# A change to a kernel

A Trainium2 kernel in raw Bass. Each change is traced through the code before it is run; then its result is given, and at the end why.

## The inputs

The reference program's inputs, by name, type and shape:

~~~text
x: float32 [8, 256, 128]
ctx_1024: float32 [8, 256, 128]
g_xattn: float32 [1]
g_ffn: float32 [1]
L0_xattn_Wq: float32 [128, 128]
L0_xattn_bq: float32 [128]
L0_xattn_Wk: float32 [128, 128]
L0_xattn_bk: float32 [128]
L0_xattn_Wv: float32 [128, 128]
L0_xattn_bv: float32 [128]
L0_xattn_Wo: float32 [128, 128]
L0_xattn_bo: float32 [128]
L0_ffn_wg: float32 [128, 8]
L0_ffn_W: float32 [8, 128, 128]
L0_ffn_b: float32 [8, 128]
~~~

## The kernel

This version passes the check below. Parts that the changes do not touch are left out, as marked.

~~~python
from contextlib import ExitStack
import concourse.bass as bass
from concourse import mybir
ALU = mybir.AluOpType
ACT = mybir.ActivationFunctionType
AX = mybir.AxisListType
F32 = mybir.dt.float32
BF16 = mybir.dt.bfloat16
P = 128
NB = 8
SEQ = 256
D = 128
H = 16
HD = D // H
TILES = SEQ // P
PAIRS = H // 2
HALF = PAIRS // 2
EXPERTS = 8
CAPACITY = NB * SEQ // EXPERTS
SLOTS = 6
HROWS = SLOTS * HD
QROWS = 2 * HROWS
KROWS = QROWS + 2
UNITS = 16
SCALE = float(HD) ** -0.5
EPS = 1e-5
BIAS_ROWS = 3 * 32
VALUES_AT = (5, 10, 14)
EXPERT_AT = (7, 9, 11, 13)
DMA = 16
def build(nc, x, ctx_in, g_xattn, g_ffn, Wq, bq, Wk, bk, Wv, bv, Wo, bo, wg, W, b_exp, out):
    es = ExitStack()
    with es:
        def sb(name, shape, dt=F32):
            return es.enter_context(nc.sbuf_tensor(name, shape, dt))
        def bank(name):
            return es.enter_context(nc.psum_tensor(name, [P, 512], F32))
        def sem(name):
            return es.enter_context(nc.semaphore(name))
        q_scr = [nc.dram_tensor(f"q_scr{i}", (SLOTS, P, SEQ), BF16, kind="Internal").ap() for i in range(2)]
        k_scr = [nc.dram_tensor(f"k_scr{i}", (SLOTS, P, SEQ), BF16, kind="Internal").ap() for i in range(2)]
        ident = sb("ident", [P, P])
        identb = sb("identb", [P, P], BF16)
        before = sb("before", [P, P], BF16)
# ... lines 45 to 75 left out
        frontT = [sb(f"frontT{i}", [P, 2, SEQ]) for i in range(2)]
        qk = sb("qk", [P, 2, SEQ])
        parts = sb("parts", [P, 3, 2, SEQ], BF16)
        rest = sb("rest", [P, 2, SEQ])
        qz = [sb(f"qz{i}", [P, 2, 2, HALF, SEQ], BF16) for i in range(2)]
        kst = [sb(f"kst{i}", [P, PAIRS, SEQ], BF16) for i in range(2)]
        vaug = [sb(f"vaug{i}", [P, TILES, H, 32]) for i in range(2)]
# ... lines 83 to 115 left out
        base = sb("base", [P, TILES, D])
        res = sb("res", [P, NB * TILES, D])
        peak_ps = [bank("peak_ps0"), bank("peak_ps1")]
        st_ps = [bank("st_ps0"), bank("st_ps1")]
        o_ps = bank("o_ps")
        front_ps = bank("front_ps")
        post_ps = bank("post_ps")
        y_ps = bank("y_ps")
        front_b = front_ps[:, :].bitcast(BF16)
        x_in, c_in = [sem("x_in0"), sem("x_in1")], [sem("c_in0"), sem("c_in1")]
# ... lines 126 to 132 left out
        frontT_mm, frontT_ready = sem("frontT_mm"), sem("frontT_ready")
        qk_mm, qk_ready = sem("qk_mm"), sem("qk_ready")
        part1_ready, rest_ready = sem("part1_ready"), sem("rest_ready")
        part2_ready, part3_ready = sem("part2_ready"), sem("part3_ready")
        v_mm, v_ready = sem("v_mm"), sem("v_ready")
        peak_mm, peak_read = sem("peak_mm"), sem("peak_read")
# ... lines 139 to 143 left out
        attnT_mm, attnT_ready, proj_mm = sem("attnT_mm"), sem("attnT_ready"), sem("proj_mm")
        xres_ready, x2_ready = sem("xres_ready"), sem("x2_ready")
        var2_ready, rstd2_ready, x2n_ready = sem("var2_ready"), sem("rstd2_ready"), sem("x2n_ready")
        x2T_mm, x2T_ready, logit_mm = sem("x2T_mm"), sem("x2T_ready"), sem("logit_mm")
        lsub_ready, lexp_ready, chosen_ready = sem("lsub_ready"), sem("lexp_ready"), sem("chosen_ready")
        gate_ready, loc_mm, kept_ready, share_ready = sem("gate_ready"), sem("loc_mm"), sem("kept_ready"), sem("share_ready")
        keptb_ready = sem("keptb_ready")
        keptT_mm, keptT_ready = sem("keptT_mm"), sem("keptT_ready")
        bias_mm, base_ready, y_mm, scaled_ready = sem("bias_mm"), sem("base_ready"), sem("y_mm"), sem("scaled_ready")
        folded, first_half = sem("folded"), sem("first_half")
        res_ready = sem("res_ready")
        stat1_done, mv1_done = sem("stat1_done"), sem("mv1_done")
        stat2_done, mv2_done = sem("stat2_done"), sem("mv2_done")
        lmax_done, score_done, smax_done = sem("lmax_done"), sem("score_done"), sem("smax_done")
        lsum_done, lrec_done, counts_done = sem("lsum_done"), sem("lrec_done"), sem("counts_done")
        tail = sem("tail")
        wqk_in, wvo_in, we_in, small_in = sem("wqk_in"), sem("wvo_in"), sem("we_in"), sem("small_in")
        bias_in, bexp_in, be_cleared = sem("bias_in"), sem("bexp_in"), sem("be_cleared")
        be_split, be_ready = sem("be_split"), sem("be_ready")
        ident_ready, const_ready, cleared, framed = sem("ident_ready"), sem("const_ready"), sem("cleared"), sem("framed")
        drawn = sem("drawn")
        wT_mm, wT_ready, weT_mm, weT_ready, tg_ready, gbo_ready = (
            sem("wT_mm"), sem("wT_ready"), sem("weT_mm"), sem("weT_ready"), sem("tg_ready"), sem("gbo_ready"))
        def wait(eng, s, batch, k=1, per=1, unit=1):
            if isinstance(batch, int):
                count = min(batch * per + k, NB * per)
                if count > 0:
                    eng.wait_ge(s, count * unit)
            else:
                eng.wait_ge(s, batch * (per * unit) + k * unit)
        def live(batch):
            return not isinstance(batch, int) or 0 <= batch < NB
        def front_of(n, cur, two):
            if isinstance(n, int) and n == -1:
                return 2, 0, 1
            if isinstance(n, int) and (n == 0 or not live(n + 2)):
                return None, None, None
            return n + 2, cur, two + 1
        def y_bank(batch, r):
            return (peak_ps + st_ps)[r] if isinstance(batch, int) and batch >= NB - 2 else y_ps
        def rows(ap, tile):
            return ap[:, bass.ds(tile, TILES), :]
        def tile_of(eng, batch):
            return batch * TILES if isinstance(batch, int) else eng.snap(batch * TILES)
        def steps(eng, step):
            for n in range(-2, 2):
                step(n, n % 2, n // 2)
            with eng.Fori(1, NB // 2 - 1) as two:
                step(two * 2, 0, two)
                step(two * 2 + 1, 1, two)
            for n in range(NB - 2, NB + 2):
                step(n, n % 2, n // 2)
        block = es.enter_context(nc.Block())
        @block.sync
        def _(sp):
            x_rows = x.rearrange("b (t p) d -> p (b t) d", p=P)
            c_rows = ctx_in.rearrange("b (t p) d -> p (b t) d", p=P)
            def load_first():
                sp.dma_start(xin[0][:], rows(x_rows, 0)).then_inc(x_in[0], DMA)
                sp.dma_start(cin[0][:], rows(c_rows, 0)).then_inc(c_in[0], DMA)
                for col, vector in ((bq_col, bq), (bk_col, bk)):
                    sp.dma_start(col[:], vector.rearrange("(p r d) -> r d p", r=2, d=HD),
                                 allow_slow_non_contiguous=True).then_inc(bias_in, DMA)
                sp.dma_start(xin[1][:], rows(x_rows, TILES)).then_inc(x_in[1], DMA)
                sp.dma_start(cin[1][:], rows(c_rows, TILES)).then_inc(c_in[1], DMA)
                sp.dma_start(w_raw[:, 2], Wv).then_inc(wvo_in, DMA)
                sp.dma_start(w_raw[:, 3], Wo).then_inc(wvo_in, DMA)
                sp.dma_start(we_raw[:], W.rearrange("e f h -> f e h")).then_inc(we_in, DMA)
                sp.dma_start(gates[:, 0:1], g_xattn.unsqueeze(0).broadcast_to([P, 1])).then_inc(small_in, DMA)
                sp.dma_start(gates[:, 1:2], g_ffn.unsqueeze(0).broadcast_to([P, 1])).then_inc(small_in, DMA)
                sp.dma_start(bv_row[:], bv.unsqueeze(0).broadcast_to([P, D])).then_inc(small_in, DMA)
                sp.dma_start(bo_row[:], bo.unsqueeze(0).broadcast_to([P, D])).then_inc(small_in, DMA)
                sp.dma_start(wg_sb[:], wg).then_inc(small_in, DMA)
                sp.wait_ge(be_cleared, 1)
                for i in range(3):
                    sp.dma_start(be_sb[32 * i:32 * i + EXPERTS], b_exp).then_inc(bexp_in, DMA)
            def load_stack(batch, par, half):
                wait(sp, st_mm, batch - 2, UNITS // 2 * (half + 1), UNITS)
                wait(sp, split_out, batch, 6, 6, DMA)
                if isinstance(batch, int) and batch < 2:
                    sp.wait_ge(cleared, 3 + batch)
                pairs = slice(half * HALF, (half + 1) * HALF)
                for r in range(2):
                    for dst, scr in ((kst[par][r * HROWS:(r + 1) * HROWS, pairs, :], k_scr[par]),
                                     (qz[par][r * HROWS:(r + 1) * HROWS, half, r, :, :], q_scr[par])):
                        src = scr.rearrange("s (r d p) q -> r s d p q", r=2, d=HD)[r, :, :, pairs, :]
                        sp.dma_start(dst, src.rearrange("s d p q -> s d (p q)")).then_inc(stack_in[half], DMA)
            def store_parts(batch, par):
                for part, ready, q_slots, k_slots in (
                        (0, part1_ready, slice(0, 3), slice(1, 6, 2)),
                        (1, part2_ready, slice(3, 5), slice(2, 5, 2)),
                        (2, part3_ready, slice(5, 6), slice(0, 1))):
                    wait(sp, ready, batch)
                    for t, scr, slots in ((0, q_scr[par], q_slots), (1, k_scr[par], k_slots)):
                        dst = scr[slots].rearrange("s z q -> z s q")
                        src = parts[:, part, t, :].unsqueeze(1).broadcast_to(list(dst.shape))
                        sp.dma_start(dst, src).then_inc(split_out, DMA)
            def load_max(batch, par, half):
                wait(sp, mT_ready, batch, half + 1, 2)
                sp.dma_start(qz[par][QROWS:KROWS, half].rearrange("a r p q -> a (r p) q"),
                             mT[half][:]).then_inc(max_in[half], DMA)
            def step(n, cur, two):
                nxt = 1 - cur
                front, par, pair = front_of(n, cur, two)
                front_tile = None if front is None else tile_of(sp, front)
                attend_tile = tile_of(sp, n)
                if isinstance(n, int) and n == -2:
                    load_first()
                elif front is not None:
                    wait(sp, xn_ready, front - 2)
                    sp.dma_start(xin[par][:], rows(x_rows, front_tile)).then_inc(x_in[par], DMA)
# ... lines 255 to 263 left out
                if isinstance(n, int) and n == -1:
# ... lines 265 to 269 left out
                    store_parts(2, 0)
                else:
                    if front is not None:
                        store_parts(front, par)
                    if live(n + 1):
                        load_max(n + 1, nxt, 0)
                    if live(n + 2):
                        load_stack(n + 2, cur, 0)
            steps(sp, step)
        @block.gpsimd
        def _(pool):
            o_rows = out.rearrange("b (t p) d -> p (b t) d", p=P)
            nc.gpsimd.memset(ident[:], 0.0).then_inc(drawn, 1)
            pool.wait_ge(drawn, 1)
            nc.gpsimd.affine_select(out=ident[:], in_=ident[:], compare_op=ALU.not_equal, fill=1.0, base=0,
                                    pattern=[[-1, P]], channel_multiplier=1).then_inc(ident_ready, 1)
            nc.gpsimd.memset(minus_half[:], -0.5).then_inc(ident_ready, 1)
            nc.gpsimd.memset(be_sb[:], 0.0).then_inc(be_cleared, 1)
            def constants():
                for i in range(2):
                    nc.gpsimd.memset(kst[i][:], 1.0).then_inc(cleared, 1)
                nc.gpsimd.memset(ones[:], 1.0).then_inc(drawn, 1)
                pool.wait_ge(ident_ready, 2)
                nc.gpsimd.tensor_copy(identb[:], ident[:]).then_inc(const_ready, 1)
                pool.wait_ge(drawn, 2)
                nc.gpsimd.affine_select(out=before[:], in_=ones[:], compare_op=ALU.is_gt, fill=0.0, base=0,
                                        pattern=[[1, P]], channel_multiplier=-1).then_inc(const_ready, 1)
                for e in range(EXPERTS):
                    nc.gpsimd.memset(rank[:, :, e:e + 1], float(EXPERTS - e)).then_inc(const_ready, 1)
            def split_bias():
                pool.wait_ge(bexp_in, 3 * DMA)
                left = (be_sb[:], be_rest[:, 0], be_rest[:, 1])
                for i in range(3):
                    nc.gpsimd.tensor_copy(be_parts[:, i], left[i]).then_inc(be_split, 1)
                    pool.wait_ge(be_split, 2 * i + 1)
                    if i < 2:
                        nc.gpsimd.tensor_tensor(left[i + 1], left[i], be_parts[:, i], ALU.subtract).then_inc(be_split, 1)
                        pool.wait_ge(be_split, 2 * i + 2)
                for i in range(3):
                    nc.gpsimd.tensor_copy(be_stack[32 * i:32 * i + 32], be_parts[32 * i:32 * i + 32, i]).then_inc(be_ready, 1)
            def front_root(batch):
                if isinstance(batch, int) and batch == 0:
                    pool.wait_ge(ident_ready, 2)
                wait(pool, var1_ready, batch)
                nc.gpsimd.tensor_tensor(rstd1[:], var1[:], minus_half[:], ALU.pow).then_inc(rstd1_ready, 1)
            def split(batch):
                wait(pool, part1_ready, batch)
                wait(pool, part2_ready, batch - 1)
                nc.gpsimd.tensor_tensor(rest[:], qk[:], parts[:, 0], ALU.subtract).then_inc(rest_ready, 1)
                wait(pool, part2_ready, batch)
                wait(pool, split_out, batch - 1, 6, 6, DMA)
                nc.gpsimd.tensor_tensor(parts[:, 2], rest[:], parts[:, 1], ALU.subtract).then_inc(part3_ready, 1)
            def fold(batch, r):
                t, half = r // 2, r % 2
                wait(pool, scaled_ready, batch, r + 1, 4)
                nc.gpsimd.tensor_tensor(fold2[:], scaled[t][:, 4 * half:4 * half + 2],
                                        scaled[t][:, 4 * half + 2:4 * half + 4], ALU.add).then_inc(folded, 1)
# ... lines 327 to 329 left out
                if half == 0:
                    wait(pool, base_ready, batch)
                    nc.gpsimd.tensor_tensor(first_sum[:, t], fold1[:], base[:, t], ALU.add).then_inc(first_half, 1)
                else:
                    wait(pool, first_half, batch, t + 1, TILES)
                    nc.gpsimd.tensor_tensor(rows(res[:], batch * TILES)[:, t], fold1[:], first_sum[:, t],
                                            ALU.add).then_inc(res_ready, 1)
            def step(n, cur, two):
                nxt = 1 - cur
                expert_tile = tile_of(pool, n - 2)
                front, par, pair = front_of(n, cur, two)
                if isinstance(n, int) and n == -1:
                    split(1)
                elif front is not None:
                    front_root(front)
                if live(n - 1):
                    wait(pool, xr_in, n - 1, 1, 1, DMA)
                    if isinstance(n, int):
                        pool.wait_ge(gbo_ready, 1)
                    nc.gpsimd.tensor_tensor(xres[nxt][:], xres[nxt][:],
                                            gbo_row[:].unsqueeze(1).broadcast_to([P, TILES, D]),
                                            ALU.add).then_inc(xres_ready, 1)
                if isinstance(n, int) and n < 0:
                    front_root(n + 3)
                if isinstance(n, int) and n == -2:
                    constants()
                if front is not None:
                    split(front)
                if isinstance(n, int) and n == -1:
                    split_bias()
                if live(n - 1):
                    wait(pool, var2_ready, n - 1)
                    nc.gpsimd.tensor_tensor(rstd2[:], var2[:], minus_half[:], ALU.pow).then_inc(rstd2_ready, 1)
                if live(n - 2):
                    last = isinstance(n, int) and n == NB + 1
                    for r in range(2 if last else 4):
                        fold(n - 2, r)
                if live(n - 2) and not last:
                    wait(pool, res_ready, n - 2, 2, 2)
                    pool.dma_start(rows(o_rows, expert_tile), rows(res[:], expert_tile)).then_inc(stored, DMA)
            steps(pool, step)
            pool.wait_ge(stored, (NB - 1) * DMA)
        @block.scalar
        def _(act):
            act.dma_start(w_raw[:, 0], Wq).then_inc(wqk_in, DMA)
            act.dma_start(w_raw[:, 1], Wk).then_inc(wqk_in, DMA)
            act.wait_ge(ident_ready, 1)
# ... lines 377 to 381 left out
            def late_setup():
                act.wait_ge(wT_mm, 4)
                nc.scalar.copy(wvT[:], post_ps[:, 0:D]).then_inc(wT_ready, 1)
                nc.scalar.copy(woT[:], post_ps[:, D:2 * D]).then_inc(wT_ready, 1)
                for half in range(2):
                    act.wait_ge(weT_mm, half + 1)
                    nc.scalar.copy(weT[:, 4 * half:4 * half + 4, :], st_ps[half][:]).then_inc(weT_ready, 1)
                act.wait_ge(small_in, 5 * DMA)
                nc.scalar.activation(tg[:], gates[:], ACT.Tanh).then_inc(tg_ready, 1)
            def copy_max(batch, half):
                wait(act, mT_mm, batch, half + 1, 2)
                wait(act, max_in[half], batch - 1, 1, 1, DMA)
                nc.scalar.copy(mT[half][:], front_b[0:4 * HALF, 0:SEQ]).then_inc(mT_ready, 1)
            def copy_front(batch, par):
                wait(act, frontT_mm, batch)
                nc.scalar.copy(frontT[par][:], front_ps[:]).then_inc(frontT_ready, 1)
            def copy_qk(batch):
                wait(act, qk_mm, batch)
                wait(act, rest_ready, batch - 1)
                for t, bias in ((0, bq_col), (1, bk_col)):
                    last = nc.scalar.activation(qk[:, t], front_ps[:, t * SEQ:(t + 1) * SEQ], ACT.Identity,
                                                bias=bias[:, 0:1])
                last.then_inc(qk_ready, 1)
            def first_part(batch):
                wait(act, qk_ready, batch)
                wait(act, split_out, batch - 1, 6, 6, DMA)
                nc.scalar.copy(parts[:, 0], qk[:]).then_inc(part1_ready, 1)
            def scale(batch, r):
                t, first = r // 2, 4 * (r % 2)
                last = isinstance(batch, int) and batch == NB - 1
                wait(act, y_mm, batch, r + 3 if last else r + 1, 4)
                if r == 0:
                    wait(act, share_ready, batch)
                if isinstance(batch, int):
                    wait(act, folded, batch - 1, 2 * r + 1, 8)
                for i in range(4):
                    last = nc.scalar.activation(scaled[t][:, first + i], y_bank(batch, r)[:, i * D:(i + 1) * D], ACT.Copy,
                                                scale=share[:, t, first + i:first + i + 1])
                last.then_inc(scaled_ready, 1)
            def step(n, cur, two):
                nxt = 1 - cur
# ... lines 423 to 427 left out
                for s in range(UNITS):
                    if live(n):
                        wait(act, st_mm, n, s + 1, UNITS)
                        wait(act, pv_mm, n - 1, s // 4 + 1, 4)
                        nc.scalar.activation(probs[:, s], st_ps[s % 2][:], ACT.Exp,
                                             scale=SCALE).then_inc(exp_ready, 1)
                    if s == 3 and live(n):
                        copy_max(n, 1)
                    if s == 1 and live(n - 1):
                        wait(act, pv_mm, n - 1, 4, 4)
                        wait(act, oT_mm, n - 2)
                        nc.scalar.copy(o_sb[:], o_ps[:]).then_inc(o_ready, 1)
                    if s == 3 and live(n - 2):
                        wait(act, keptT_mm, n - 2)
                        nc.scalar.copy(keptT[:], y_ps[:, :].bitcast(BF16)[0:BIAS_ROWS, 0:SEQ]).then_inc(keptT_ready, 1)
                    if s == 4 and front is not None:
                        copy_front(front, par)
                    if s == 6 and live(n - 1):
                        wait(act, attnT_mm, n - 1)
                        nc.scalar.copy(attnT[:], post_ps[:, 0:SEQ]).then_inc(attnT_ready, 1)
                    if s == 6 and front is not None:
                        copy_qk(front)
                    if s == 6 and front is not None:
                        first_part(front)
                    if s in EXPERT_AT and live(n - 2):
                        r = EXPERT_AT.index(s)
                        if not (isinstance(n, int) and n == NB + 1 and r >= 2):
                            scale(n - 2, r)
                    if s == 9 and live(n + 1):
                        copy_max(n + 1, 0)
                    if s == 11 and live(n - 1):
                        wait(act, x2T_mm, n - 1)
                        nc.scalar.copy(x2T[nxt][:], post_ps[:, 0:SEQ]).then_inc(x2T_ready, 1)
                    if s == 15 and live(n - 1):
                        wait(act, lsub_ready, n - 1)
                        nc.scalar.activation(lexp[:], lsub[:], ACT.Exp).then_inc(lexp_ready, 1)
                if isinstance(n, int) and n == -2:
                    late_setup()
            steps(act, step)
            wait(act, res_ready, NB - 1, 2, 2)
            act.dma_start(out.rearrange("b (t p) d -> p (b t) d", p=P)[:, (NB - 1) * TILES:],
                          res[:, (NB - 1) * TILES:]).then_inc(last_stored, DMA)
            act.wait_ge(last_stored, DMA)
        @block.vector
        def _(dve):
            def peak(batch, s):
                half, p, r = s // 8, (s % 8) // 2, s % 2
                wait(dve, peak_mm, batch, s + 1, UNITS)
                nc.vector.tensor_reduce(negmax[:, half, :, r, p], peak_ps[s % 2][:].rearrange("z (t k) -> z t k", t=TILES),
                                        axis=AX.X, op=ALU.max, negate=True).then_inc(peak_read, 1)
            def split_max(batch, half, between=None):
                src = negmax[:, half].rearrange("z t r p -> z t (r p)")
                wait(dve, peak_read, batch, 8 * (half + 1), UNITS)
                nc.vector.tensor_copy(mneg[:, half, :, 0, :], src).then_inc(hi_ready, 1)
                if between is not None:
                    between()
                wait(dve, hi_ready, batch, half + 1, 2)
                nc.vector.tensor_tensor(mneg[:, half, :, 1, :], src, mneg[:, half, :, 0, :],
                                        ALU.subtract).then_inc(mneg_ready, 1)
            def statistics(src, stat, stat_done):
                for t in range(TILES):
                    last = nc.vector.bn_stats(stat[:, t], src[:, t])
                last.then_inc(stat_done, 1)
            def variance(batch, stat, mv, var, mv_done, var_ready):
                for t in range(TILES):
                    last = nc.vector.bn_aggr(mv[:, t], stat[:, t])
                last.then_inc(mv_done, 1)
                wait(dve, mv_done, batch)
                nc.vector.tensor_scalar(var[:], mv[:, :, 1], EPS, None, ALU.add).then_inc(var_ready, 1)
            def norm(dst, src, mv, rstd, ready):
                for t in range(TILES):
                    last = nc.vector.tensor_scalar(dst[:, t], src[:, t], mv[:, t, 0:1], rstd[:, t:t + 1],
                                                   ALU.subtract, ALU.mult)
                last.then_inc(ready, 1)
            def front_norm(batch, par):
                wait(dve, rstd1_ready, batch)
                wait(dve, frontT_mm, batch - 1)
                norm(xn, xin[par], mv1, rstd1, xn_ready)
            def second_part(batch):
                wait(dve, rest_ready, batch)
                nc.vector.tensor_copy(parts[:, 1], rest[:]).then_inc(part2_ready, 1)
            def place_v(batch, par):
                wait(dve, v_mm, batch)
# ... lines 511 to 521 left out
            def normalise(batch):
                wait(dve, oT_mm, batch)
                oT = post_ps[:].rearrange("z (g c) -> z g c", c=32)
                nc.vector.reciprocal(rsum[:], oT[:, :, 2 * HD:2 * HD + 2]).then_inc(rsum_ready, 1)
                wait(dve, rsum_ready, batch)
                wait(dve, attnT_mm, batch - 1)
                nc.vector.tensor_tensor(
                    attn[:].rearrange("z t (g r d) -> z (t g) r d", r=2, d=HD),
                    oT[:, :, 0:2 * HD].rearrange("z g (r d) -> z g r d", r=2),
                    rsum[:].unsqueeze(3).broadcast_to([P, TILES * PAIRS, 2, HD]), ALU.mult).then_inc(attn_ready, 1)
            def residual(batch, par):
                wait(dve, proj_mm, batch)
                wait(dve, xres_ready, batch)
                nc.vector.scalar_tensor_tensor(x2[par][:].rearrange("z t d -> z (t d)"), post_ps[:, 0:SEQ], tg[:, 0:1],
                                               xres[par][:].rearrange("z t d -> z (t d)"),
                                               ALU.mult, ALU.add).then_inc(x2_ready, 1)
                wait(dve, x2_ready, batch)
                statistics(x2[par], stat2, stat2_done)
            def choose(batch):
# ... lines 541 to 544 left out
                nc.vector.tensor_tensor(lsub[:], logits, lmax[:].unsqueeze(2).broadcast_to([P, TILES, EXPERTS]),
                                        ALU.subtract).then_inc(lsub_ready, 1)
                wait(dve, lsub_ready, batch)
                nc.vector.scalar_tensor_tensor(score[:], lsub[:], 0.0, rank[:], ALU.is_ge, ALU.mult).then_inc(score_done, 1)
# ... lines 549 to 553 left out
            def total(batch):
                wait(dve, lexp_ready, batch)
                nc.vector.tensor_reduce(lsum[:], lexp[:], axis=AX.X, op=ALU.add).then_inc(lsum_done, 1)
            def weigh(batch):
                wait(dve, lsum_done, batch)
                nc.vector.reciprocal(lrec[:], lsum[:]).then_inc(lrec_done, 1)
            def gate_tokens(batch):
                wait(dve, lrec_done, batch)
                nc.vector.tensor_scalar(gate[:], lrec[:], tg[:, 1:2], None, ALU.mult).then_inc(gate_ready, 1)
            def keep(batch, par):
                wait(dve, loc_mm, batch)
                loc = post_ps[:, 0:TILES * EXPERTS].rearrange("z (t e) -> z t e", t=TILES)
                nc.vector.scalar_tensor_tensor(kept[:], loc, float(CAPACITY), chosen[:],
                                               ALU.is_lt, ALU.mult).then_inc(kept_ready, 1)
                nc.vector.tensor_tensor(counts[:], counts[:], chosen[:, 0], ALU.add).then_inc(counts_done, 1)
                wait(dve, kept_ready, batch)
                nc.vector.tensor_copy(kept_b[:, :, :, 0:EXPERTS],
                                      kept[:].unsqueeze(2).broadcast_to([P, TILES, 3, EXPERTS])).then_inc(keptb_ready, 1)
                wait(dve, gate_ready, batch)
                nc.vector.tensor_tensor(share[:], kept[:], gate[:].unsqueeze(2).broadcast_to([P, TILES, EXPERTS]),
                                        ALU.mult).then_inc(share_ready, 1)
                wait(dve, counts_done, batch, 1, TILES)
                nc.vector.tensor_tensor(counts[:], counts[:], chosen[:, 1], ALU.add).then_inc(counts_done, 1)
            def take_base(batch, par):
                wait(dve, bias_mm, batch)
                if isinstance(batch, int):
                    wait(dve, res_ready, batch - 1, 2, 2)
                for t in range(TILES):
                    last = nc.vector.scalar_tensor_tensor(base[:, t], y_ps[:, t * D:(t + 1) * D], gate[:, t:t + 1],
                                                          x2[par][:, t], ALU.mult, ALU.add)
                last.then_inc(base_ready, 1)
            def clear_stack(i):
                nc.vector.memset(qz[i][:].rearrange("z h r p q -> z (h r p q)").bitcast(mybir.dt.uint32), 0).then_inc(cleared, 1)
            def clear():
                for i in range(2):
                    nc.vector.memset(vaug[i][:], 0.0).then_inc(framed, 1)
                nc.vector.memset(counts[:], 0.0)
                nc.vector.memset(kept_b[:], 0.0)
                dve.wait_ge(framed, 2)
                for i in range(2):
                    frame = vaug[i][:].rearrange("z t (p r) c -> z t p (r c)", r=2)
                    for r in range(2):
                        column = r * 32 + 2 * HD + r
                        nc.vector.memset(frame[:, :, :, column:column + 1], 1.0)
                clear_stack(1)
            def first_norm():
                dve.wait_ge(x_in[1], DMA)
                statistics(xin[1], stat1, stat1_done)
                wait(dve, stat1_done, 1)
                variance(1, stat1, mv1, var1, mv1_done, var1_ready)
                front_norm(1, 1)
            def last_tile():
                batch, t = NB - 1, 1
                wait(dve, share_ready, batch)
                for r in (2, 3):
                    first = 4 * (r % 2)
                    wait(dve, y_mm, batch, r - 1, 4)
                    wait(dve, folded, batch - 1, 2 * r + 1, 8)
                    nc.vector.tensor_tensor(scaled[t][:, first:first + 4],
                                            y_bank(batch, r)[:].rearrange("z (e d) -> z e d", e=4),
                                            share[:, t, first:first + 4].unsqueeze(2).broadcast_to([P, 4, D]),
                                            ALU.mult).then_inc(tail, 1)
                take_base(batch, batch % 2)
                steps_of = ((tail4, scaled[t][:, 0:4], scaled[t][:, 4:8]), (tail2, tail4[:, 0:2], tail4[:, 2:4]),
                            (tail1, tail2[:, 0:1], tail2[:, 1:2]))
                for i, (dst, a, b) in enumerate(steps_of):
                    dve.wait_ge(tail, 2 + i)
                    nc.vector.tensor_tensor(dst[:], a, b, ALU.add).then_inc(tail, 1)
                dve.wait_ge(tail, 5)
                wait(dve, base_ready, batch)
                nc.vector.tensor_tensor(rows(res[:], batch * TILES)[:, t], tail1[:, 0], base[:, t],
                                        ALU.add).then_inc(res_ready, 1)
            def gated_bias():
                dve.wait_ge(small_in, 5 * DMA)
                dve.wait_ge(tg_ready, 1)
                nc.vector.tensor_scalar(gbo_row[:], bo_row[:], tg[:, 0:1], None, ALU.mult).then_inc(gbo_ready, 1)
            def step(n, cur, two):
                nxt = 1 - cur
# ... lines 632 to 635 left out
                if isinstance(n, int) and n == -2:
                    clear_stack(0)
                if live(n):
                    split_max(n, 1, (lambda: total(n - 2)) if live(n - 2) else None)
                elif live(n - 2):
                    total(n - 2)
                if live(n - 2):
                    weigh(n - 2)
                for s in range(UNITS):
                    if s == 9 and live(n - 1):
                        wait(dve, stat2_done, n - 1)
                    if s == 1 and front is not None:
                        wait(dve, stat1_done, front)
                    if live(n + 1):
                        peak(n + 1, s)
                    if s == 0 and live(n - 2):
                        gate_tokens(n - 2)
                    if s == 0 and front is not None:
                        wait(dve, x_in[par], pair, 1, 1, DMA)
                        statistics(xin[par], stat1, stat1_done)
                    if s == 1 and live(n - 2):
                        keep(n - 2, cur)
                    if s == 1 and front is not None:
                        variance(front, stat1, mv1, var1, mv1_done, var1_ready)
                    if s == 2 and front is not None:
                        front_norm(front, par)
                        if isinstance(n, int) and n == -2:
                            first_norm()
                            clear()
                    if s == 3 and live(n - 1):
                        normalise(n - 1)
                    if s == 5 and live(n - 2) and not (isinstance(n, int) and n == NB + 1):
                        take_base(n - 2, cur)
                    if s == 7 and live(n + 1):
                        split_max(n + 1, 0)
                    if s == 8 and live(n - 1):
                        residual(n - 1, nxt)
                    if s == (12 if isinstance(n, int) and n == -1 else 8) and front is not None:
                        second_part(front)
                    if s == 9 and live(n - 1):
                        variance(n - 1, stat2, mv2, var2, mv2_done, var2_ready)
                    if s == 10 and live(n - 1):
                        wait(dve, rstd2_ready, n - 1)
                        wait(dve, x2T_mm, n - 2)
                        norm(x2n, x2[nxt], mv2, rstd2, x2n_ready)
                    if s == 12 and live(n + 1) and not (isinstance(n, int) and n == -1):
                        place_v(n + 1, nxt)
                    if s == 13 and live(n - 1):
                        choose(n - 1)
                if isinstance(n, int) and n == NB + 1:
                    last_tile()
                if isinstance(n, int) and n == -2:
                    gated_bias()
            steps(dve, step)
        @block.tensor
        def _(pe):
            def turn_weights(pairs, ready):
                for dst, src in pairs:
                    last = nc.tensor.transpose(dst, src, ident[:])
                last.then_inc(ready, 1)
# ... lines 696 to 700 left out
            def late_setup():
                pe.wait_ge(wvo_in, 2 * DMA)
                turn_weights([(post_ps[:, 0:D], w_raw[:, 2])], wT_mm)
                turn_weights([(post_ps[:, D:2 * D], w_raw[:, 3])], wT_mm)
                pe.wait_ge(we_in, DMA)
                for half in range(2):
                    turn_weights([(st_ps[half][:, i * D:(i + 1) * D], we_raw[:, 4 * half + i]) for i in range(4)], weT_mm)
            def peak(batch, par, s):
                half, p, r = s // 8, s // 2, s % 2
                if s % 8 == 0:
                    wait(pe, stack_in[half], batch, 4, 4, DMA)
                wait(pe, peak_read, batch, s - 1, UNITS)
                for t in range(TILES):
                    last = nc.tensor.matmul(peak_ps[s % 2][:, t * SEQ:(t + 1) * SEQ],
                                            qz[par][0:QROWS, half, r, p % HALF, t * P:(t + 1) * P], kst[par][0:QROWS, p, :],
                                            start=True, stop=True)
                last.then_inc(peak_mm, 1)
            def scores(batch, par, s):
                half, t, g = s // 8, (s % 8) // 4, s % 4
                p = half * HALF + g
                if s % 8 == 0:
                    wait(pe, max_in[half], batch, 1, 1, DMA)
                wait(pe, exp_ready, batch, s - 1, UNITS)
                nc.tensor.matmul(st_ps[s % 2][:], kst[par][0:KROWS, p, t * P:(t + 1) * P], qz[par][0:KROWS, half, :, g, :],
                                 start=True, stop=True).then_inc(st_mm, 1)
            def values(batch, par, quarter):
# ... lines 727 to 738 left out
            def turn_max(batch, half):
                if isinstance(batch, int) and batch < 2:
                    wait(pe, qk_ready, 2)
                    wait(pe, mT_ready, 0, 1 + batch - (half == 0 and batch == 0), 2)
                if half == 0:
                    wait(pe, qk_ready, batch + 1)
                else:
                    wait(pe, v_ready, batch)
                wait(pe, mneg_ready, batch, half + 1, 2)
# ... lines 748 to 751 left out
            def turn_front(batch, par, two):
                if isinstance(batch, int) and batch == 1:
                    wait(pe, qk_ready, 0)
                if isinstance(batch, int) and batch == 2:
                    wait(pe, v_ready, 0)
                else:
                    wait(pe, mT_ready, batch - 2, 2, 2)
                wait(pe, xn_ready, batch)
# ... lines 760 to 764 left out
            def project_qk(batch, par):
                wait(pe, frontT_ready, batch)
                for i, w in ((0, wqT), (1, wkT)):
                    last = nc.tensor.matmul(front_ps[:, i * SEQ:(i + 1) * SEQ], w[:].rearrange("z r d p -> z (r d p)"),
                                            frontT[par][:, i], start=True, stop=True)
                last.then_inc(qk_mm, 1)
            def project_v(batch, par):
                if isinstance(batch, int) and batch == 0:
                    pe.wait_ge(wT_ready, 4)
                    wait(pe, qk_ready, 1)
                else:
                    wait(pe, mT_ready, batch, 1, 2)
                for t in range(TILES):
                    last = nc.tensor.matmul(front_ps[:, t * D:(t + 1) * D], frontT[par][:, 1, t * P:(t + 1) * P], wvT[:],
                                            start=True, stop=True)
                last.then_inc(v_mm, 1)
            def turn_o(batch):
                wait(pe, o_ready, batch)
                wait(pe, kept_ready, batch - 1)
                for t in range(TILES):
                    for half in range(2):
                        last = nc.tensor.transpose(post_ps[:, (t * 2 + half) * P:(t * 2 + half + 1) * P],
                                                   o_sb[:, half, t * P:(t + 1) * P], ident[:])
                last.then_inc(oT_mm, 1)
            def turn_attn(batch):
                wait(pe, attn_ready, batch)
                for t in range(TILES):
                    last = nc.tensor.transpose(post_ps[:, t * P:(t + 1) * P], attn[:, t], ident[:])
                last.then_inc(attnT_mm, 1)
            def project_o(batch):
                wait(pe, attnT_ready, batch)
                for t in range(TILES):
                    last = nc.tensor.matmul(post_ps[:, t * D:(t + 1) * D], attnT[:, t * P:(t + 1) * P], woT[:],
                                            start=True, stop=True)
                last.then_inc(proj_mm, 1)
            def turn_x2(batch):
                wait(pe, x2n_ready, batch)
                for t in range(TILES):
                    last = nc.tensor.transpose(post_ps[:, t * P:(t + 1) * P], x2n[:, t], ident[:])
                last.then_inc(x2T_mm, 1)
            def route(batch, par):
                wait(pe, x2T_ready, batch)
                for t in range(TILES):
                    last = nc.tensor.matmul(post_ps[:, t * EXPERTS:(t + 1) * EXPERTS], x2T[par][:, t * P:(t + 1) * P],
                                            wg_sb[:], start=True, stop=True)
                last.then_inc(logit_mm, 1)
            def locate(batch):
                wait(pe, chosen_ready, batch)
                for t in range(TILES):
                    dst = post_ps[:, t * EXPERTS:(t + 1) * EXPERTS]
                    nc.tensor.matmul(dst, before[:], chosen[:, t], start=True, stop=False)
                    if t == 1:
                        nc.tensor.matmul(dst, ones[:], chosen[:, 0], start=False, stop=False)
                    last = nc.tensor.matmul(dst, ones[:], counts[:], start=False, stop=True)
                last.then_inc(loc_mm, 1)
            def turn_kept(batch):
                wait(pe, keptb_ready, batch)
                for t in range(TILES):
                    last = nc.tensor.transpose(y_ps[:, :].bitcast(BF16)[0:BIAS_ROWS, t * P:(t + 1) * P],
                                               kept_b[:, t].rearrange("z i c -> z (i c)"), identb[:])
                last.then_inc(keptT_mm, 1)
            def expert_bias(batch):
                wait(pe, keptT_ready, batch)
                for t in range(TILES):
                    last = nc.tensor.matmul(y_ps[:, t * D:(t + 1) * D], keptT[:, t * P:(t + 1) * P], be_stack[:],
                                            start=True, stop=True)
                last.then_inc(bias_mm, 1)
            def expert(batch, par, r):
                t, first = r // 2, 4 * (r % 2)
                if isinstance(batch, int) and batch == NB - 1:
                    wait(pe, x2T_ready, batch)
                    wait(pe, scaled_ready, batch - 1, 4, 4)
                elif isinstance(batch, int) and batch == NB - 2:
                    wait(pe, peak_read, NB - 1, UNITS, UNITS)
                    wait(pe, exp_ready, NB - 1, UNITS, UNITS)
                elif r == 0:
                    wait(pe, base_ready, batch)
                else:
                    wait(pe, scaled_ready, batch, r, 4)
                nc.tensor.matmul(y_bank(batch, r)[:], x2T[par][:, t * P:(t + 1) * P],
                                 weT[:, first:first + 4].rearrange("z e d -> z (e d)"), start=True, stop=True).then_inc(y_mm, 1)
            def step(n, cur, two):
                nxt = 1 - cur
                if isinstance(n, int) and n == 1:
                    pe.wait_ge(be_ready, 3)
                if isinstance(n, int) and n == 0:
                    pe.wait_ge(weT_ready, 2)
                front, par, pair = front_of(n, cur, two)
                if isinstance(n, int) and n == -1:
                    turn_front(1, 1, 0)
                    project_qk(1, 1)
                    project_v(0, 0)
                for s in range(UNITS):
                    if live(n + 1):
                        peak(n + 1, nxt, s)
                    if live(n):
                        scores(n, cur, s)
                    if s == 0 and live(n - 2) and not (isinstance(n, int) and n == NB + 1):
                        locate(n - 2)
                    if s == 3 and live(n):
# ... lines 865 to 867 left out
                    if s in VALUES_AT and live(n):
                        values(n, cur, VALUES_AT.index(s))
                    if s == 3 and live(n - 2) and not (isinstance(n, int) and n == NB + 1):
                        turn_kept(n - 2)
                    if s == 3 and live(n - 1):
                        turn_o(n - 1)
                    if s == 4 and front is not None:
                        turn_front(front, par, pair)
                    if s == 5 and live(n - 2) and not (isinstance(n, int) and n == NB + 1):
                        expert_bias(n - 2)
                    if s == 6 and live(n - 1):
                        turn_attn(n - 1)
                    if s == 6 and front is not None:
                        project_qk(front, par)
                    if s == 8 and live(n - 1):
                        project_o(n - 1)
                    if s in EXPERT_AT and live(n - 2) and not (isinstance(n, int) and n == NB + 1):
                        expert(n - 2, cur, EXPERT_AT.index(s))
                    if s == 9 and live(n + 1):
# ... lines 887 to 890 left out
                    if s == 11 and live(n - 1):
                        turn_x2(n - 1)
                    if s == 12 and live(n + 1) and not (isinstance(n, int) and n == -1):
                        project_v(n + 1, nxt)
                    if s == 13 and live(n - 1):
                        route(n - 1, nxt)
                if isinstance(n, int) and n == NB:
                    for r in (2, 3, 0, 1):
                        expert(n - 1, nxt, r)
# ... lines 900 to 908 left out
_INS = ['x', 'ctx_1024', 'g_xattn', 'g_ffn', 'L0_xattn_Wq', 'L0_xattn_bq', 'L0_xattn_Wk', 'L0_xattn_bk',
        'L0_xattn_Wv', 'L0_xattn_bv', 'L0_xattn_Wo', 'L0_xattn_bo', 'L0_ffn_wg', 'L0_ffn_W', 'L0_ffn_b']
def kernel(**inputs):
# ... lines 912 to 916 left out
    for name in _INS:
        a = _np.ascontiguousarray(inputs[name])
        arrays[f"in_{name}"] = a
        args.append(nc.dram_tensor(f"in_{name}", a.shape, mybir.dt.from_np(a.dtype), kind="ExternalInput").ap())
    o = nc.dram_tensor("out_0", (NB, SEQ, D), F32, kind="ExternalOutput").ap()
    build(nc, *args, o)
    r = _run(nc, [arrays], core_ids=[0])
    return r.results[0]["out_0"]
~~~

## The check

Each version is built for the chip and then run in the instruction-level simulator with its race detector on. The run must end, and the outputs must be finite and agree with the reference within bounds. A version can fail by a data race, a semaphore race, a deadlock, NaN or inf, wrong values, a read of memory that it has not written, or a refusal by the build. The simulator fills memory that was never written with NaN and refuses most reads of bytes that still belong to an earlier tile.

## Change 1, to the kernel above

~~~diff
--- before.py
+++ after.py
@@ -180,7 +180,9 @@
                 return None, None, None
             return n + 2, cur, two + 1
         def y_bank(batch, r):
-            return (peak_ps + st_ps)[r] if isinstance(batch, int) and batch >= NB - 2 else y_ps
+            if isinstance(batch, int) and batch >= NB - 2:
+                return (peak_ps + st_ps)[r if batch == NB - 2 else (r + 2) % 4]
+            return y_ps
         def rows(ap, tile):
             return ap[:, bass.ds(tile, TILES), :]
         def tile_of(eng, batch):
@@ -288,6 +290,7 @@
             def constants():
                 for i in range(2):
                     nc.gpsimd.memset(kst[i][:], 1.0).then_inc(cleared, 1)
+            def more_constants():
                 nc.gpsimd.memset(ones[:], 1.0).then_inc(drawn, 1)
                 pool.wait_ge(ident_ready, 2)
                 nc.gpsimd.tensor_copy(identb[:], ident[:]).then_inc(const_ready, 1)
@@ -353,7 +356,8 @@
                     front_root(n + 3)
                 if isinstance(n, int) and n == -2:
                     constants()
-                if front is not None:
+                    more_constants()
+                if front is not None and not (isinstance(n, int) and n == -2):
                     split(front)
                 if isinstance(n, int) and n == -1:
                     split_bias()
@@ -447,7 +451,7 @@
                         nc.scalar.copy(attnT[:], post_ps[:, 0:SEQ]).then_inc(attnT_ready, 1)
                     if s == 6 and front is not None:
                         copy_qk(front)
-                    if s == 6 and front is not None:
+                    if s == 6 and front is not None and not (isinstance(n, int) and n == -2):
                         first_part(front)
                     if s in EXPERT_AT and live(n - 2):
                         r = EXPERT_AT.index(s)
@@ -595,13 +599,21 @@
                     for r in range(2):
                         column = r * 32 + 2 * HD + r
                         nc.vector.memset(frame[:, :, :, column:column + 1], 1.0)
-                clear_stack(1)
             def first_norm():
                 dve.wait_ge(x_in[1], DMA)
                 statistics(xin[1], stat1, stat1_done)
                 wait(dve, stat1_done, 1)
                 variance(1, stat1, mv1, var1, mv1_done, var1_ready)
                 front_norm(1, 1)
+            def first_split():
+                wait(dve, qk_ready, 0)
+                nc.vector.tensor_copy(parts[:, 0], qk[:]).then_inc(part1_ready, 1)
+                wait(dve, part1_ready, 0)
+                nc.vector.tensor_tensor(rest[:], qk[:], parts[:, 0], ALU.subtract).then_inc(rest_ready, 1)
+                wait(dve, rest_ready, 0)
+                nc.vector.tensor_copy(parts[:, 1], rest[:]).then_inc(part2_ready, 1)
+                wait(dve, part2_ready, 0)
+                nc.vector.tensor_tensor(parts[:, 2], rest[:], parts[:, 1], ALU.subtract).then_inc(part3_ready, 1)
             def last_tile():
                 batch, t = NB - 1, 1
                 wait(dve, share_ready, batch)
@@ -662,6 +674,8 @@
                         if isinstance(n, int) and n == -2:
                             first_norm()
                             clear()
+                            first_split()
+                            clear_stack(1)
                     if s == 3 and live(n - 1):
                         normalise(n - 1)
                     if s == 5 and live(n - 2) and not (isinstance(n, int) and n == NB + 1):
@@ -670,7 +684,8 @@
                         split_max(n + 1, 0)
                     if s == 8 and live(n - 1):
                         residual(n - 1, nxt)
-                    if s == (12 if isinstance(n, int) and n == -1 else 8) and front is not None:
+                    if s == (12 if isinstance(n, int) and n == -1 else 8) and front is not None and not (
+                            isinstance(n, int) and n == -2):
                         second_part(front)
                     if s == 9 and live(n - 1):
                         variance(n - 1, stat2, mv2, var2, mv2_done, var2_ready)
@@ -833,7 +848,7 @@
                 t, first = r // 2, 4 * (r % 2)
                 if isinstance(batch, int) and batch == NB - 1:
                     wait(pe, x2T_ready, batch)
-                    wait(pe, scaled_ready, batch - 1, 4, 4)
+                    wait(pe, scaled_ready, batch - 1, (r + 2) % 4 + 1, 4)
                 elif isinstance(batch, int) and batch == NB - 2:
                     wait(pe, peak_read, NB - 1, UNITS, UNITS)
                     wait(pe, exp_ready, NB - 1, UNITS, UNITS)
~~~

### Trace

1. Hunks in diff order.
 - `y_bank`: batch NB-1 = 7 gets index `(r + 2) % 4` into peak_ps0, peak_ps1, st_ps0, st_ps1; batch 6 keeps `r`.
 - `constants` is cut into `constants` and `more_constants` (kst, ones, identb, before, rank).
 - Pool: both are called at n = -2, and `split(front)` is skipped there (rest, parts[:, 2]).
 - ACT: `first_part(front)` is skipped at n = -2 (parts[:, 0], part1_ready).
 - DVE: `clear_stack(1)` leaves `clear`; new `first_split` (qk, parts, rest; part1_ready, rest_ready, part2_ready, part3_ready); both are called after `clear()`.
 - DVE: `second_part(front)` is skipped at n = -2.
 - PE: the batch-7 wait on scaled_ready becomes `(r + 2) % 4 + 1`.

2. Bank map. Batch 6 uses r=0 peak0, r=1 peak1, r=2 st0, r=3 st1. Batch 7 uses r=2 peak0, r=3 peak1, r=0 st0, r=1 st1. PE issues `for r in (2, 3, 0, 1)` at n = 8, after batch 6's four experts. The waits are `(r + 2) % 4 + 1` with per=4:
 - r=2: scaled_ready ≥ 25, so `scale(6, 0)`, the reader of peak0, is done.
 - r=3: ≥ 26, peak1 is read.
 - r=0: ≥ 27, st0 is read.
 - r=1: ≥ 28, st1 is read.
 Each write follows the last read of its own bank. The increment sits on the last of four activations, and the Trainium skill's PSUM page calls ScalarE's queue strict FIFO.

3. Do the batch-7 readers look in the right bank after the right matmul? `scale(7, r)` waits y_mm at `r + 3`: r=0 takes the third matmul issued, which is expert r=0, and reads st0 through the same `y_bank`. `last_tile` waits `r - 1`: r=2 takes the first (peak0), r=3 the second (peak1). Matmuls complete in program order, as the Trainium skill's TensorE page says. The pairing holds.

4. Could two engines share a bank now? While PE writes peak0 for batch 7, ACT may read peak1, st0 or st1: other banks. Earlier users of these banks are DVE peak reductions and ACT exponentials of batch 7. PE has already waited `peak_read, NB - 1, UNITS` and `exp_ready, NB - 1, UNITS` ahead of batch 6's experts. At n = 8 and n = 9 neither `live(n)` nor `live(n + 1)` holds, so no peak or score matmul follows. The new waits are never larger than the old 28, so no new cycle arises there.

5. `more_constants` runs directly after `constants`, in the old order, and `drawn` still reaches 2 before `before` is drawn. Nothing changes on Pool there.

6. Who produces batch 0's split? At n = -2, `front_of` gives front 0, par 0. The three skipped calls together produced part1, rest, part2 and part3 once each, and `first_split` increments each of the four semaphores once. Counts for later batches are kept: `split(1)` still waits part1_ready ≥ 2, and `copy_qk(1)` still waits rest_ready ≥ 1.

7. Inside `first_split`: the copy into parts[:, 0] waits `qk_ready, 0` (≥ 1). The subtract waits part1_ready ≥ 1, the second copy rest_ready ≥ 1, the last subtract part2_ready ≥ 1. Each same-engine read-after-write has a semaphore, which the Trainium skill's VectorE page requires. Operands are SBUF F32 and BF16 starting at partition 0; `tensor_tensor` and `tensor_copy` on them are legal on DVE. The values are the same high, middle and low parts.

8. Can DVE block for ever at `qk_ready, 0`? Follow it back. `copy_qk(0)` on ACT (s = 6) needs qk_mm from `project_qk(0)`, which needs frontT_ready from `copy_front(0)`, which needs frontT_mm from `turn_front(0)`, which waits `xn_ready, 0`. That comes from `front_norm(front, par)`, issued on DVE before `first_split`. `copy_qk(0)` waits rest_ready with count 0, so nothing. Pool's `front_root(0)` and `front_root(1)` need var1_ready values that DVE also gives earlier, in s = 1 and `first_norm()`. No printed link needs `clear_stack(1)` or anything later on DVE. The setup lines of ACT and PE that make wqT and wkT, and lines of `turn_front`, are left out; they are not guessed at.

9. Does delaying `clear_stack(1)` upset SP? `load_stack(0)` waits `cleared` ≥ 3. The four increments are kst0 then kst1 on Pool, and qz0 then qz1 on DVE. Any three of them include kst0 and qz0, so the threshold proves what batch 0 overwrites, in whichever order the two engines arrive. `load_stack(1)` waits 4, all of them. DVE reaches `clear_stack(1)` after part3, without waiting on SP's `load_stack`, so SP's wait on `cleared` cannot hold it back.

10. qk overwritten too early? `copy_qk(1)` waits rest_ready ≥ 1. That increment rides on the DVE subtract, the last reader of qk; the first copy had finished earlier through part1_ready. Ordered.

11. The removed same-engine order on Pool: `split(1)` writes rest, and the last reader of batch 0's rest is now DVE's part3 subtract. `split(1)` waits part2_ready ≥ 1 only, which does not cover that subtract by itself. Is there another path? It also waits part1_ready ≥ 2. The second increment is ACT's `first_part(1)`, which waits `split_out, batch - 1, 6, 6, DMA` = 96. All six stores need SP's wait on part3_ready ≥ 1, which rides on that DVE subtract. So the rest write is ordered through ACT, the DMAs and SP. The call of `first_part(1)` itself is in ACT's left-out lines; its body is printed.

12. The other parts at batch 1: ACT's parts[:, 0] write waits split_out 96, so the DMAs have read it. DVE's `second_part(1)` waits rest_ready ≥ 2, from Pool after part1_ready 2, hence after split_out 96. Pool's parts[:, 2] write waits split_out 96 in its own line. No store of batch 0 is still reading.

13. Semaphores with two incrementing engines. part1_ready: DVE gives 1 and ACT gives 2 after split_out 96, which depends on SP's wait for ≥ 1. DVE's own wait for ≥ 1 precedes part3, hence split_out, hence ACT's increment. rest_ready: DVE gives 1; Pool gives 2 after part1_ready 2, and `copy_qk(1)`'s wait for ≥ 1 precedes qk_ready 2 and so `first_part(1)`. part3_ready: DVE gives 1; Pool gives 2 after split_out 96, later than SP's wait. part2_ready stays with DVE. No wait can be met by a stray increment.

14. ACT without `first_part(0)`: it goes on to `late_setup`, whose waits (wT_mm, weT_mm, small_in) come from PE and SP. DVE's `gated_bias` waits tg_ready from there, after `first_split`, with no dependence back. vaug, counts and kept_b keep their place on DVE.

15. Weighing: the riskiest new access is Pool's rewrite of `rest` for batch 1 against DVE's part3 read. It is closed by `wait(act, split_out, batch - 1, 6, 6, DMA)` in `first_part`, through part1_ready. The bank rotation matches its waits and no cycle was found. What remains open lies in left-out setup lines. The forecast is a pass.

Verdict before the run: it passes the check (chance of passing: 90 in 100).

### Result

The version failed with a semaphore race.

~~~text
SemaphoreRace: SP (I-81) waits for semaphore $188 cleared >= 3, which can be met by Pool (I-344) (incremented it to 2), Pool (I-345) (incremented it to 3) and also by Pool (I-344) (incremented it to 2), DVE (I-1502) (incremented it to 4): on hardware the wait may pass after either.
~~~

## Trying a fix

The message says SP's wait for `cleared >= 3` has two possible last increments: Pool I-345, which made it 3, or DVE I-1502, which made it 4. The four increments are qz0 on DVE, kst0 and kst1 on Pool, and qz1 on DVE. Thus qz0, kst0, kst1 reach 3, and so do qz0, kst0, qz1. Step 9 saw that both sets protect batch 0, but not that qz1's increment must be ordered. Formerly `clear_stack(1)` preceded `second_part(0)`, hence the `split_out` count of 96 for which SP waits first. The change moved it behind `first_split()`, after part3, so it is ordered neither before nor after SP's wait. A repair must order qz1 after the counted three; a DVE wait directly before its memset does that and keeps the early split.

~~~diff
--- before.py
+++ after.py
@@ -676,4 +676,5 @@
                             clear()
                             first_split()
+                            dve.wait_ge(cleared, 3)
                             clear_stack(1)
                     if s == 3 and live(n - 1):
~~~

With DVE waiting for 3, only qz0, kst0 and kst1 can supply that count, and qz1 follows all of them, so SP's wait has one set. Pool reaches both kst memsets after `front_root(0)` and `front_root(1)`, whose variances DVE gives earlier, so no cycle arises. The remaining risk is that skipping Pool's `split(0)` removed an order of `identb` before PE's first use; left-out waits on `const_ready` likely cover it. Chance of passing: 86 in 100.

The patched version passed the check.

The run confirms that the added wait settles the race on `cleared`, in the simulator alone, since the patched version was not run on a chip. It adds more order than needed: DVE now holds the memset of `qz[1]` for Pool's two `kst` memsets, which write other tensors. "A repair must order qz1 after the counted three" is false: separate semaphores would serve too. The remark on `const_ready` guessed at left-out lines.

## Why change 1 failed

An increment that a wait did not count is safe if ordered after that wait or after the counted ones. In the passing kernel Pool's two were fixed as well: SP's `split_out` wait needed `part3_ready` from Pool's `split(0)`, after `constants()`. By the code only the checker objects: each engine clears index 0 first, and the PSUM page named in step 2 calls both queues strict FIFO.

The trace in hindsight. Step 9 stood on the failing line and closed it: "Any three of them include kst0 and qz0, so the threshold proves what batch 0 overwrites, in whichever order the two engines arrive." That holds for the data. It does not answer whether two different sets of increments can meet the wait, and "in whichever order" concedes that they can.

Step 13 asked that question, but only of part1_ready, rest_ready, part2_ready and part3_ready. Its conclusion, "No wait can be met by a stray increment", left out `cleared`, which Pool and DVE both raise too.

Step 11 asked whether an order was lost when work left Pool, but only for `rest`. The printed code showed the same loss here: `constants()` precedes `split(front)` on Pool, and `load_stack` waits for `split_out` just before `cleared`. Step 15 says "What remains open lies in left-out setup lines", which is false: the refused wait and its four increments are all printed. The bank and part checks in steps 2 to 4 and 12 hold.

To carry over. When work moves from one engine to another, take each wait on a semaphore that two engines raise, and list which increments the earlier waits still guarantee. If two different sets can reach the threshold, this checker refuses the wait even where every set protects the data.
